# A change to a kernel

A Trainium2 kernel in Tile for eight cores. Each change is traced through the code before it is run; then its result is given, and at the end why.

## The inputs

From the reference program:

~~~python
kernel_name = 'mk_seq_preln_d1_jaxref_r4_3fe075'
~~~

The reference program's inputs, by name, type and shape, before any split over the cores:

~~~text
L0_attn_inputs: bfloat16 [16, 512, 256]
L0_attn_W_qkv: bfloat16 [256, 4096]
L0_attn_W_out: bfloat16 [2048, 256]
L0_ffn_U1: bfloat16 [256, 64]
L0_ffn_V1: bfloat16 [64, 1024]
L0_ffn_b1: bfloat16 [1024]
L0_ffn_U2: bfloat16 [1024, 64]
L0_ffn_V2: bfloat16 [64, 256]
L0_ffn_b2: bfloat16 [256]
~~~

## The kernel

This version passes the check below.

~~~python
import math
import numpy as np
import concourse.bass as bass
import concourse.tile as tile
from concourse import mybir
from concourse.libnrt import PhysicalAddress
from concourse.replica_groups import get_dma_mask_from_physical, logical_to_physical_core_id
FP = mybir.dt.float32
BF = mybir.dt.bfloat16
ACT = mybir.ActivationFunctionType
ALU = mybir.AluOpType
NB, S, D = 2, 512, 256
NH, NKV, HD = 32, 16, 64
NG = 8
EPS = 1e-5
def input_shard_spec():
    return {"L0_attn_inputs": (("core_a", "core_b", "hbm"), None, None)}
def _slopes():
    base = 2.0 ** (-(2.0 ** (-(math.log2(NH) - 3))))
    return (base ** np.arange(1, NH + 1, dtype=np.float32)).astype(np.float32)
def kernel(tc: tile.TileContext, ins: dict, outs: list) -> None:
    nc = tc.nc
    x_in = ins["L0_attn_inputs"]
    wqkv = ins["L0_attn_W_qkv"]
    wout = ins["L0_attn_W_out"]
    out = outs[0]
    slopes = _slopes()
    p = np.arange(128, dtype=np.float32)
    bias_np = np.zeros((128, NH * 4), np.float32)
    for h in range(NH):
        for d in range(4):
            bias_np[:, h * 4 + d] = slopes[h] * (p - 56.0 - 128.0 * d)
    bias_dr = nc.inline_tensor(bias_np, name="alibi_bias_tab")
    cst_dr = nc.inline_tensor(np.eye(128, dtype=np.float32), name="const_tab")
    from contextlib import ExitStack
    with ExitStack() as es:
        cpool = es.enter_context(tc.tile_pool(name="cpool", bufs=1))
        wpool = es.enter_context(tc.tile_pool(name="wpool", bufs=1))
        qkpool = es.enter_context(tc.tile_pool(name="qkpool", bufs=3))
        apool = es.enter_context(tc.tile_pool(name="apool", bufs=1))
        spool = es.enter_context(tc.tile_pool(name="spool", bufs=2))
        ppool = es.enter_context(tc.tile_pool(name="ppool", bufs=4))
        fpool = es.enter_context(tc.tile_pool(name="fpool", bufs=2))
        ps_sc = es.enter_context(tc.tile_pool(name="ps_sc", bufs=2, space=bass.MemoryType.PSUM))
        ps_r = es.enter_context(tc.tile_pool(name="ps_r", bufs=4, space=bass.MemoryType.PSUM))
        x_sb = cpool.tile([128, 8, D], BF, name="x_sb")
        for b in range(2):
            eng = (nc.sync, nc.scalar)[b]
            eng.dma_start(out=x_sb[:, b * 4 : b * 4 + 4, :], in_=x_in[b, :, :].rearrange("(t p) d -> p t d", p=128))
        ident = cpool.tile([128, 128], BF, name="ident")
        nc.gpsimd.dma_start(out=ident[:], in_=cst_dr[:, :])
        btab = cpool.tile([128, NH * 4], FP, name="btab")
        nc.gpsimd.dma_start(out=btab[:], in_=bias_dr[:, :])
        nhalf = cpool.tile([128, 8], FP, name="nhalf")
        nc.gpsimd.memset(nhalf[:], -0.5)
        wq = wpool.tile([128, 4, 2048], BF, name="wq", offset=0)
        wk = wpool.tile([128, 4, 1024], BF, name="wk", offset=16384)
        wv = wpool.tile([128, 4, 1024], BF, name="wv", offset=24576)
        def load_w(dst, n0, n1, c0, eng):
            for half in range(2):
                eng.dma_start(
                    out=dst[64 * half : 64 * half + 64, :, n0:n1],
                    in_=wqkv[:, c0 + n0 : c0 + n1].rearrange("(c p) n -> p c n", p=64),
                )
        load_w(wk, 0, 256, 2048, nc.scalar)
        load_w(wq, 0, 256, 0, nc.sync)
        load_w(wv, 0, 256, 3072, nc.scalar)
        load_w(wq, 256, 2048, 0, nc.sync)
        load_w(wk, 256, 1024, 2048, nc.sync)
        load_w(wv, 256, 1024, 3072, nc.sync)
        wo = cpool.tile([128, 24, D], BF, name="wo")
        for half in range(2):
            nc.sync.dma_start(
                out=wo[64 * half : 64 * half + 64, :, :], in_=wout[0 : 24 * HD, :].rearrange("(h p) n -> p h n", p=64)
            )
        wo2 = cpool.tile([128, 2, 2, D], BF, name="wo2")
        for gg in range(2):
            for s in range(2):
                r0 = (24 + 4 * gg + 2 * s) * HD
                nc.sync.dma_start(
                    out=wo2[64 * s : 64 * s + 64, gg, :, :], in_=wout[r0 : r0 + 2 * HD, :].rearrange("(r p) n -> p r n", p=64)
                )
        u1 = cpool.tile([128, 2, 64], BF, name="u1")
        nc.sync.dma_start(out=u1[:], in_=ins["L0_ffn_U1"][:, :].rearrange("(k p) r -> p k r", p=128))
        v1 = cpool.tile([65, 1024], BF, name="v1")
        nc.sync.dma_start(out=v1[0:64, :], in_=ins["L0_ffn_V1"][:, :])
        nc.sync.dma_start(out=v1[64:65, :], in_=ins["L0_ffn_b1"][:].rearrange("(o n) -> o n", o=1))
        u2 = cpool.tile([128, 8, 64], BF, name="u2")
        nc.sync.dma_start(out=u2[:], in_=ins["L0_ffn_U2"][:, :].rearrange("(f p) r -> p f r", p=128))
        v2 = cpool.tile([65, D], BF, name="v2")
        nc.sync.dma_start(out=v2[0:64, :], in_=ins["L0_ffn_V2"][:, :])
        nc.sync.dma_start(out=v2[64:65, :], in_=ins["L0_ffn_b2"][:].rearrange("(o n) -> o n", o=1))
        def ln(src, ntile, dst, tag):
            mv = spool.tile([128, ntile, 2], FP, name="mv_" + tag)
            for i in range(ntile):
                st = spool.tile([128, 6], FP, name="st_" + tag)
                nc.vector.bn_stats(out=st[:], in_=src(i))
                nc.vector.bn_aggr(out=mv[:, i, :], in_=st[:])
            rs = spool.tile([128, ntile], FP, name="rs_" + tag)
            ve = spool.tile([128, ntile], FP, name="ve_" + tag)
            nc.vector.tensor_scalar(out=ve[:], in0=mv[:, :, 1], scalar1=EPS, scalar2=None, op0=ALU.add)
            nc.gpsimd.tensor_tensor(out=rs[:], in0=ve[:], in1=nhalf[:, 0:ntile], op=ALU.pow)
            for i in range(ntile):
                nc.vector.tensor_scalar(
                    out=dst(i), in0=src(i), scalar1=mv[:, i, 0:1], scalar2=rs[:, i : i + 1],
                    op0=ALU.subtract, op1=ALU.mult,
                )
        xn = cpool.tile([128, 8, D], BF, name="xn")
        xnT = cpool.tile([128, 4, S], BF, name="xnT")
        pt1 = [ps_r.tile([128, 2, S], BF, name="pt%d" % i, tag="rot") for i in range(2)]
        for b in range(2):
            ln(lambda i: x_sb[:, b * 4 + i, :], 4, lambda i: xn[:, b * 4 + i, :], "ln1")
            lo, hi = 64 * b, 64 * b + 64
            for t in range(4):
                for c in range(4):
                    nc.tensor.transpose(
                        out=pt1[c // 2][lo:hi, c % 2, t * 128 : (t + 1) * 128],
                        in_=xn[:, b * 4 + t, c * 64 : c * 64 + 64], identity=ident,
                    )
        nc.vector.tensor_copy(out=xnT[:, 0:2, :], in_=pt1[0][:])
        nc.scalar.copy(out=xnT[:, 2:4, :], in_=pt1[1][:])
        qk, vt, wg = {}, {}, {}
        def reorder(g, lo_eng, hi_eng):
            t = qkpool.tile([128, 4, 3, 2, 64], BF, name="wg", tag="wg", bufs=2)
            wg[g] = t
            kv = wk[64:128, :, g * 128 : (g + 1) * 128].rearrange("p c (s n) -> p c s n", n=64)
            for s in range(2):
                hi_eng(out=t[64:128, :, 2, s, :], in_=kv[:, :, 1 - s, :])
            for s in range(2):
                w = wq[:, :, g * 256 + s * 128 : g * 256 + s * 128 + 128].rearrange("p c (r n) -> p c r n", n=64)
                lo_eng(out=t[0:64, :, 0:2, s, :], in_=w[0:64])
                hi_eng(out=t[64:128, :, 0:2, 1 - s, :], in_=w[64:128])
        def proj_qk(g, r):
            if g not in qk:
                qk[g] = qkpool.tile([128, 3, 2, S], BF, name="qk", tag="qk")
            pb = [ps_r.tile([128, S], FP, name="pqk%d" % i, tag="rot") for i in range(2)]
            def step(c0, c1):
                for c in range(c0, c1):
                    for hf in range(2):
                        lo, hi = 64 * hf, 64 * hf + 64
                        if r == 2 and hf == 0:
                            w = wk[lo:hi, c, g * 128 : (g + 1) * 128]
                        else:
                            w = wg[g][lo:hi, c, r, :, :].rearrange("p s n -> p (s n)")
                        nc.tensor.matmul(pb[hf][:], lhsT=w, rhs=xnT[lo:hi, c, :], start=(c == 0), stop=(c == 3))
            step(0, 2)
            yield
            step(2, 4)
            for hf in range(2):
                eng = nc.scalar.copy if g == 0 and hf == 1 and r != 1 else nc.vector.tensor_copy
                eng(out=qk[g][:, r, hf, :], in_=pb[hf][:])
            yield
        def proj_v(g):
            vt[g] = qkpool.tile([128, 2, 4, 2, 65], BF, name="vt", tag="vt", bufs=4)
            nc.gpsimd.memset(vt[g][:, :, :, :, 64:65], 1.0)
            pb = [ps_r.tile([128, 4, 128], FP, name="pv%d" % i, tag="rot") for i in range(2)]
            def step(t0, t1):
                for t in range(t0, t1):
                    for c in range(4):
                        for hf in range(2):
                            lo, hi = 64 * hf, 64 * hf + 64
                            nc.tensor.matmul(
                                pb[hf][:, t, :], lhsT=xnT[lo:hi, c, t * 128 : (t + 1) * 128],
                                rhs=wv[lo:hi, c, g * 128 : (g + 1) * 128], start=(c == 0), stop=(c == 3),
                            )
            step(0, 2)
            yield
            step(2, 4)
            for hf in range(2):
                nc.vector.tensor_copy(
                    out=vt[g][:, hf, :, :, 0:64], in_=pb[hf][:].rearrange("p t (a n) -> p t a n", n=64)
                )
            yield
        def proj(g):
            yield from proj_qk(g, 2)
            yield from proj_qk(g, 0)
            yield from proj_qk(g, 1)
            yield from proj_v(g)
        def layout(i0, i1):
            spans, idx, o = {}, {}, 0
            for d in range(4):
                js = [j for j in range(4) if i0 <= j + d < i1]
                spans[d] = (o, js)
                for j in js:
                    idx[(j, j + d)] = o
                    o += 1
            return spans, idx
        PIECES = {"full": (0, 4, ((0,), (1,), (2, 3))), "lo": (0, 2, ((0, 1),)), "hi": (2, 4, ((0, 2), (1, 3)))}
        def scores(pt, spec, piece):
            i0, i1, tiles = PIECES[piece]
            spans, _ = layout(i0, i1)
            same = spec[0][3] == spec[1][3]
            for dl in tiles:
                sc = ps_sc.tile([128, 2, S], FP, name="sc", tag="sc")
                off = 0
                parts = []
                for d in dl:
                    o, js = spans[d]
                    for k, j in enumerate(js):
                        for hf in range(2):
                            lo, hi = 64 * hf, 64 * hf + 64
                            g, r, sl, h = spec[hf]
                            nc.tensor.matmul(
                                sc[:, hf, off + k * 128 : off + (k + 1) * 128],
                                lhsT=qk[g][lo:hi, 2, sl, j * 128 : (j + 1) * 128],
                                rhs=qk[g][lo:hi, r, sl, (j + d) * 128 : (j + d + 1) * 128],
                                start=True, stop=True,
                            )
                    parts.append((d, off, o, len(js)))
                    off += len(js) * 128
                for d, po, o, n in parts:
                    for hs in ((slice(0, 2),) if same else (slice(0, 1), slice(1, 2))):
                        h = spec[hs.start][3]
                        nc.scalar.activation(
                            out=pt[:, hs, o : o + n, :],
                            in_=sc[:, hs, po : po + n * 128].rearrange("p s (j q) -> p s j q", q=128),
                            func=ACT.Exp, bias=btab[:, h * 4 + d : h * 4 + d + 1], scale=0.125,
                        )
                    if d == 0:
                        nc.gpsimd.affine_select(
                            out=pt[:, :, o : o + n, :], in_=pt[:, :, o : o + n, :], pattern=[[0, 2], [0, n], [1, 128]],
                            compare_op=ALU.is_ge, fill=0.0, base=0, channel_multiplier=-1,
                        )
                yield
        rl = cpool.tile([128, NH, 2, 4], FP, name="rl")
        def av(pt, s, g, hh, b, odst, piece):
            a = hh // 2
            h = 4 * g + hh
            i0, i1, _ = PIECES[piece]
            ni = i1 - i0
            _, idx = layout(i0, i1)
            u = ps_r.tile([128, ni, 65], FP, name="u", tag="rot")
            for i in range(i0, i1):
                for j in range(i + 1):
                    nc.tensor.matmul(
                        u[:, i - i0, :], lhsT=pt[:, s, idx[(j, i)], :], rhs=vt[g][:, b, j, a, :],
                        start=(j == 0), stop=(j == i),
                    )
            nc.vector.reciprocal(out=rl[:, h, b, i0:i1], in_=u[:, :, 64])
            nc.vector.tensor_tensor(
                out=odst, in0=u[:, :, 0:64], in1=rl[:, h, b, i0:i1].unsqueeze(2).broadcast_to([128, ni, 64]), op=ALU.mult
            )
        att = apool.tile([128, 24, S], BF, name="att")
        att2 = apool.tile([128, 2, 4, S], BF, name="att2")
        yacc = cpool.tile([128, 8, D], FP, name="yacc")
        def outproj_main(tp, k):
            i0 = [b * 4 + 2 * tp for b in range(2)]
            pb = [ps_r.tile([128, 2, D], FP, name="po%d" % i, tag="rot") for i in range(2)]
            for kk in range(2):
                t = 2 * tp + kk
                for h in range(24):
                    for b in range(2):
                        lo, hi = 64 * b, 64 * b + 64
                        nc.tensor.matmul(
                            pb[b][:, kk, :], lhsT=att[lo:hi, h, t * 128 : (t + 1) * 128], rhs=wo[lo:hi, h, :],
                            start=(h == 0), stop=(h == 23),
                        )
                    if h % 8 == 7 and not (kk == 1 and h == 23):
                        yield
            for b in range(2):
                nc.vector.tensor_tensor(
                    out=yacc[:, i0[b] : i0[b] + 2, :], in0=pb[b][:], in1=x_sb[:, i0[b] : i0[b] + 2, :], op=ALU.add
                )
            yield
        def run(gen, n=1):
            for _ in range(n):
                if next(gen, "end") == "end":
                    return
        def chain(gens):
            for x in gens:
                yield from x
        reorder(0, nc.gpsimd.tensor_copy, nc.scalar.copy)
        run(proj_qk(0, 2), 100)
        run(proj_qk(0, 0), 100)
        reorder(1, nc.gpsimd.tensor_copy, nc.gpsimd.tensor_copy)
        fills = chain([proj_qk(0, 1), proj_v(0)] + [proj(g) for g in range(1, NG)])
        nfill = 4 + 8 * (NG - 1)
        done = 0
        pts = {}
        osb = {}
        def av_main(n):
            g, hh = n // 4, n % 4
            if hh == 0:
                osb[g] = spool.tile([128, 4, 4, 2, 64], BF, name="osb", tag="osb")
            for b in range(2):
                av(pts[n], b ^ (hh // 2), g, hh, b, osb[g][:, hh, :, b, :], "full")
            if hh == 3:
                nc.sync.dma_start_transpose(
                    out=att[:, 4 * g : 4 * g + 4, :].rearrange("p h (i q) -> p (h i) q", q=128),
                    in_=osb[g][:].rearrange("p h i b d -> p (h i b d)"),
                )
        for n in range(24):
            g, hh = n // 4, n % 4
            if hh == 0 and g + 2 < NG:
                reorder(g + 2, nc.gpsimd.tensor_copy, nc.gpsimd.tensor_copy)
            a, r = hh // 2, hh % 2
            pts[n] = ppool.tile([128, 2, 10, 128], BF, name="P", tag="P")
            sc = scores(pts[n], [(g, r, a ^ hf, n) for hf in range(2)], "full")
            for k in range(2):
                run(sc)
                want = -(-(2 * n + k + 1) * nfill // 48)
                run(fills, want - done)
                done = want
            run(sc, 2)
            if n > 0:
                av_main(n - 1)
        TOK = {0: (0, 0, 4), 1: (1, 0, 2), 2: (1, 2, 4)}
        NAME = {0: "full", 1: "lo", 2: "hi"}
        def scores_tail(pc, q):
            b = TOK[pc][0]
            gg, r = q // 2, q % 2
            pts[(pc, q)] = ppool.tile([128, 2, 10, 128], BF, name="P", tag="P")
            return scores(
                pts[(pc, q)], [(6 + gg, r, b, 24 + 4 * gg + 2 * (hf ^ b) + r) for hf in range(2)], NAME[pc]
            )
        def av_tail(pc, q):
            b, i0, i1 = TOK[pc]
            ni = i1 - i0
            gg, r = q // 2, q % 2
            o2 = spool.tile([128, ni, 2, 64], BF, name="o2", tag="o2_%d" % ni)
            for s in range(2):
                av(pts[(pc, q)], s ^ b, 6 + gg, 2 * s + r, b, o2[:, :, s, :], NAME[pc])
            dst = att2[:, b, q, i0 * 128 : i1 * 128]
            if q < 3:
                nc.sync.dma_start_transpose(
                    out=dst.rearrange("p (i q) -> p i q", q=128), in_=o2[:].rearrange("p i s d -> p (i s d)")
                )
            else:
                pt = ps_r.tile([128, ni * 128], BF, name="pto", tag="rot")
                for i in range(ni):
                    nc.tensor.transpose(
                        out=pt[:, i * 128 : (i + 1) * 128], in_=o2[:, i, :, :].rearrange("p s d -> p (s d)"), identity=ident
                    )
                nc.vector.tensor_copy(out=dst, in_=pt[:])
        ysb = [fpool.tile([128, TOK[pc][2] - TOK[pc][1], D], BF, name="ysb%d" % pc, bufs=1) for pc in range(3)]
        pTs = {}
        def tail_a(pc):
            b, t0, t1 = TOK[pc]
            nt = t1 - t0
            xn2 = fpool.tile([128, nt, D], BF, name="xn2", tag="xn2_%d" % nt)
            for tp in range(nt // 2):
                po = ps_r.tile([128, 2, D], FP, name="po", tag="rot")
                for kk in range(2):
                    t = t0 + 2 * tp + kk
                    for q in range(4):
                        nc.tensor.matmul(
                            po[:, kk, :], lhsT=att2[:, b, q, t * 128 : (t + 1) * 128], rhs=wo2[:, q // 2, q % 2, :],
                            start=(q == 0), stop=(q == 3),
                        )
                i0 = b * 4 + t0 + 2 * tp
                nc.vector.tensor_tensor(out=yacc[:, i0 : i0 + 2, :], in0=po[:], in1=yacc[:, i0 : i0 + 2, :], op=ALU.add)
                ln(lambda i: yacc[:, i0 + i, :], 2, lambda i: xn2[:, 2 * tp + i, :], "ln2")
                yield
            xT = fpool.tile([128, 2, nt * 128], BF, name="xT", tag="xT%d" % nt)
            pt = ps_r.tile([128, 2, nt, 128], BF, name="pt2", tag="rot")
            for i in range(nt):
                for k in range(2):
                    nc.tensor.transpose(out=pt[:, k, i, :], in_=xn2[:, i, k * 128 : (k + 1) * 128], identity=ident)
            nc.vector.tensor_copy(out=xT[:], in_=pt[:].rearrange("p k i q -> p k (i q)"))
            yield
            pp = ps_r.tile([64, nt * 128], FP, name="pp", tag="rot")
            for k in range(2):
                nc.tensor.matmul(pp[:], lhsT=u1[:, k, :], rhs=xT[:, k, :], start=(k == 0), stop=(k == 1))
            nc.vector.tensor_copy(out=pTs[pc][0:64, :], in_=pp[:])
            yield
        for pc in range(3):
            nt = TOK[pc][2] - TOK[pc][1]
            pTs[pc] = fpool.tile([65, nt * 128], BF, name="pT%d" % pc, bufs=1)
            nc.gpsimd.memset(pTs[pc][64:65, :], 1.0)
        qTs = {}
        for pc in range(3):
            nt = TOK[pc][2] - TOK[pc][1]
            qTs[pc] = fpool.tile([65, nt * 128], BF, name="qT%d" % pc, bufs=1)
            nc.gpsimd.memset(qTs[pc][64:65, :], 1.0)
        def tail_b(pc):
            b, t0, t1 = TOK[pc]
            n = (t1 - t0) * 128
            nf = 1024 // n
            hT = fpool.tile([128, 8, n], BF, name="hT", tag="hT%d" % n, bufs=512 // n)
            for fp in range(8 // nf):
                hp = ps_sc.tile([128, nf, n], FP, name="hp", tag="sc")
                for q in range(nf):
                    f = nf * fp + q
                    nc.tensor.matmul(hp[:, q, :], lhsT=v1[:, f * 128 : (f + 1) * 128], rhs=pTs[pc][:], start=True, stop=True)
                nc.scalar.activation(out=hT[:, nf * fp : nf * fp + nf, :], in_=hp[:], func=ACT.Gelu_apprx_tanh)
                yield
            qp = ps_r.tile([64, n], FP, name="qp", tag="rot")
            for f in range(8):
                nc.tensor.matmul(qp[:], lhsT=u2[:, f, :], rhs=hT[:, f, :], start=(f == 0), stop=(f == 7))
            nc.vector.tensor_copy(out=qTs[pc][0:64, :], in_=qp[:])
            yield
            for tp in range((t1 - t0) // 2):
                yp = ps_r.tile([128, 2, D], FP, name="yp", tag="rot")
                for k in range(2):
                    i = 2 * tp + k
                    nc.tensor.matmul(yp[:, k, :], lhsT=qTs[pc][:, i * 128 : (i + 1) * 128], rhs=v2[:], start=True, stop=True)
                i0 = b * 4 + t0 + 2 * tp
                nc.vector.tensor_tensor(
                    out=ysb[pc][:, 2 * tp : 2 * tp + 2, :], in0=yp[:], in1=yacc[:, i0 : i0 + 2, :], op=ALU.add
                )
            yield
        om = chain(outproj_main(tp, 0) for tp in range(2))
        a0, a1, a2 = (tail_a(pc) for pc in range(3))
        b0, b1, b2 = (tail_b(pc) for pc in range(3))
        plan = {
            (0, 0): [[om], []], (0, 1): [[om], [om, om]], (0, 2): [[om], [om, om]], (0, 3): [[om], [om, om]],
            (1, 0): [[om]], (1, 1): [[om]], (1, 2): [[om]], (1, 3): [[]],
            (2, 0): [[a0], [a0]], (2, 1): [[a1], [a0]], (2, 2): [[a0], [a1]], (2, 3): [[a1], []],
        }
        prev = None
        for pc in range(3):
            for q in range(4):
                sc = scores_tail(pc, q)
                for grp in plan[(pc, q)]:
                    run(sc)
                    for x in grp:
                        run(x)
                run(sc, 4)
                if prev is None:
                    av_main(23)
                else:
                    av_tail(*prev)
                prev = (pc, q)
        run(b0, 2)
        av_tail(2, 3)
        for x in (a2, b0, b0, a2, b1, a2, b1, b2, b0, b2, b1, b0, b1):
            run(x)
        run(b2, 100)
        for x in (om, a0, a1, a2, b0, b1):
            run(x, 100)
        land = [
            wpool.tile([128, 8, TOK[pc][2] - TOK[pc][1], D], BF, name="land%d" % pc, offset=o * 16384 // 2)
            for pc, o in ((0, 0), (1, 2), (2, 3))
        ]
        with tc.collective(replica_groups=[list(range(8))], shared_outs=[x[:] for x in land], sems=3) as cc:
            for arm in tc.SwitchCoreId([mybir.EngineType.Pool, mybir.EngineType.SP], n=128):
                rank = arm.logical % 8
                root_phys = logical_to_physical_core_id(arm.logical - rank, arm.node_id_4)
                if rank == 0:
                    total = 0
                    cc.wait_entry_barrier(synchronizes=[x[:] for x in land])
                    for r in range(1, 8):
                        sp = logical_to_physical_core_id(arm.logical + r, arm.node_id_4)
                        total += bin(get_dma_mask_from_physical(sp, root_phys)).count("1")
                    for pc in range(3):
                        b, t0, t1 = TOK[pc]
                        def dst(r):
                            return out[2 * r + b, t0 * 128 : t1 * 128, :].rearrange("(t p) d -> p t d", p=128)
                        nc.sync.dma_start(out=dst(0), in_=ysb[pc][:])
                        cc.wait_inc(cc.sems[pc], total, acquire=[land[pc][:]])
                        for r in range(1, 8):
                            nc.sync.dma_start(out=dst(r), in_=land[pc][:, r])
                else:
                    pa = PhysicalAddress.from_phys(root_phys, node_id=arm.node_id_4)
                    for pc in range(3):
                        cc.remote_dma(
                            land[pc][:, rank].rearrange("p t d -> p (t d)"), ysb[pc][:].rearrange("p t d -> p (t d)"),
                            remote_sem=cc.sems[pc], pid=pa.pnc, routing_id=pa.rid,
                            dma_engine_mask=get_dma_mask_from_physical(arm.pa.phys, root_phys),
                        )
~~~

## The check

Each version is built for the chip and then run in the instruction-level simulator with its race detector on. The run must end, and the outputs must be finite and agree with the reference within bounds. A version can fail by a data race, a semaphore race, a deadlock, NaN or inf, wrong values, a read of memory that it has not written, or a refusal by the build. The simulator fills memory that was never written with NaN and refuses most reads of bytes that still belong to an earlier tile. Tile gives a tile its slot at its first write; tiles of one tag take their slots in the order in which the code first writes them, while other ready work may be reordered; a deadlock over slots is found when the kernel is built.

## Change 1, to the kernel above

~~~diff
--- before.py
+++ after.py
@@ -90,7 +90,7 @@
         v2 = cpool.tile([65, D], BF, name="v2")
         nc.sync.dma_start(out=v2[0:64, :], in_=ins["L0_ffn_V2"][:, :])
         nc.sync.dma_start(out=v2[64:65, :], in_=ins["L0_ffn_b2"][:].rearrange("(o n) -> o n", o=1))
-        def ln(src, ntile, dst, tag):
+        def ln_stats(src, ntile, tag):
             mv = spool.tile([128, ntile, 2], FP, name="mv_" + tag)
             for i in range(ntile):
                 st = spool.tile([128, 6], FP, name="st_" + tag)
@@ -100,11 +100,15 @@
             ve = spool.tile([128, ntile], FP, name="ve_" + tag)
             nc.vector.tensor_scalar(out=ve[:], in0=mv[:, :, 1], scalar1=EPS, scalar2=None, op0=ALU.add)
             nc.gpsimd.tensor_tensor(out=rs[:], in0=ve[:], in1=nhalf[:, 0:ntile], op=ALU.pow)
+            return mv, rs
+        def ln_apply(src, ntile, dst, mv, rs):
             for i in range(ntile):
                 nc.vector.tensor_scalar(
                     out=dst(i), in0=src(i), scalar1=mv[:, i, 0:1], scalar2=rs[:, i : i + 1],
                     op0=ALU.subtract, op1=ALU.mult,
                 )
+        def ln(src, ntile, dst, tag):
+            ln_apply(src, ntile, dst, *ln_stats(src, ntile, tag))
         xn = cpool.tile([128, 8, D], BF, name="xn")
         xnT = cpool.tile([128, 4, S], BF, name="xnT")
         pt1 = [ps_r.tile([128, 2, S], BF, name="pt%d" % i, tag="rot") for i in range(2)]
@@ -246,17 +250,17 @@
         def outproj_main(tp, k):
             i0 = [b * 4 + 2 * tp for b in range(2)]
             pb = [ps_r.tile([128, 2, D], FP, name="po%d" % i, tag="rot") for i in range(2)]
-            for kk in range(2):
+            for kk, h0, h1 in ((0, 0, 8), (0, 8, 16), (0, 16, 24), (1, 0, 8), (1, 8, 16), (1, 16, 24)):
                 t = 2 * tp + kk
-                for h in range(24):
+                for h in range(h0, h1):
                     for b in range(2):
                         lo, hi = 64 * b, 64 * b + 64
                         nc.tensor.matmul(
                             pb[b][:, kk, :], lhsT=att[lo:hi, h, t * 128 : (t + 1) * 128], rhs=wo[lo:hi, h, :],
                             start=(h == 0), stop=(h == 23),
                         )
-                    if h % 8 == 7 and not (kk == 1 and h == 23):
-                        yield
+                if (kk, h0) != (1, 16):
+                    yield
             for b in range(2):
                 nc.vector.tensor_tensor(
                     out=yacc[:, i0[b] : i0[b] + 2, :], in0=pb[b][:], in1=x_sb[:, i0[b] : i0[b] + 2, :], op=ALU.add
@@ -304,130 +308,149 @@
             run(sc, 2)
             if n > 0:
                 av_main(n - 1)
-        TOK = {0: (0, 0, 4), 1: (1, 0, 2), 2: (1, 2, 4)}
-        NAME = {0: "full", 1: "lo", 2: "hi"}
-        def scores_tail(pc, q):
-            b = TOK[pc][0]
-            gg, r = q // 2, q % 2
-            pts[(pc, q)] = ppool.tile([128, 2, 10, 128], BF, name="P", tag="P")
-            return scores(
-                pts[(pc, q)], [(6 + gg, r, b, 24 + 4 * gg + 2 * (hf ^ b) + r) for hf in range(2)], NAME[pc]
-            )
-        def av_tail(pc, q):
-            b, i0, i1 = TOK[pc]
-            ni = i1 - i0
-            gg, r = q // 2, q % 2
-            o2 = spool.tile([128, ni, 2, 64], BF, name="o2", tag="o2_%d" % ni)
-            for s in range(2):
-                av(pts[(pc, q)], s ^ b, 6 + gg, 2 * s + r, b, o2[:, :, s, :], NAME[pc])
-            dst = att2[:, b, q, i0 * 128 : i1 * 128]
-            if q < 3:
-                nc.sync.dma_start_transpose(
-                    out=dst.rearrange("p (i q) -> p i q", q=128), in_=o2[:].rearrange("p i s d -> p (i s d)")
-                )
-            else:
-                pt = ps_r.tile([128, ni * 128], BF, name="pto", tag="rot")
-                for i in range(ni):
-                    nc.tensor.transpose(
-                        out=pt[:, i * 128 : (i + 1) * 128], in_=o2[:, i, :, :].rearrange("p s d -> p (s d)"), identity=ident
+        E = mybir.EngineType
+        with tc.manual_schedule(engines={E.PE, E.Activation, E.DVE, E.Pool}):
+            TOK = {0: (0, 0, 4), 1: (1, 0, 2), 2: (1, 2, 4)}
+            NAME = {0: "full", 1: "lo", 2: "hi"}
+            def scores_tail(pc, q):
+                b = TOK[pc][0]
+                gg, r = q // 2, q % 2
+                pts[(pc, q)] = ppool.tile([128, 2, 10, 128], BF, name="P", tag="P")
+                return scores(
+                    pts[(pc, q)], [(6 + gg, r, b, 24 + 4 * gg + 2 * (hf ^ b) + r) for hf in range(2)], NAME[pc]
+                )
+            def av_tail(pc, q):
+                b, i0, i1 = TOK[pc]
+                ni = i1 - i0
+                gg, r = q // 2, q % 2
+                o2 = spool.tile([128, ni, 2, 64], BF, name="o2", tag="o2_%d" % ni, bufs=3)
+                for s in range(2):
+                    av(pts[(pc, q)], s ^ b, 6 + gg, 2 * s + r, b, o2[:, :, s, :], NAME[pc])
+                dst = att2[:, b, q, i0 * 128 : i1 * 128]
+                if q < 3:
+                    nc.sync.dma_start_transpose(
+                        out=dst.rearrange("p (i q) -> p i q", q=128), in_=o2[:].rearrange("p i s d -> p (i s d)")
                     )
-                nc.vector.tensor_copy(out=dst, in_=pt[:])
-        ysb = [fpool.tile([128, TOK[pc][2] - TOK[pc][1], D], BF, name="ysb%d" % pc, bufs=1) for pc in range(3)]
-        pTs = {}
-        def tail_a(pc):
-            b, t0, t1 = TOK[pc]
-            nt = t1 - t0
-            xn2 = fpool.tile([128, nt, D], BF, name="xn2", tag="xn2_%d" % nt)
-            for tp in range(nt // 2):
-                po = ps_r.tile([128, 2, D], FP, name="po", tag="rot")
-                for kk in range(2):
-                    t = t0 + 2 * tp + kk
-                    for q in range(4):
-                        nc.tensor.matmul(
-                            po[:, kk, :], lhsT=att2[:, b, q, t * 128 : (t + 1) * 128], rhs=wo2[:, q // 2, q % 2, :],
-                            start=(q == 0), stop=(q == 3),
-                        )
-                i0 = b * 4 + t0 + 2 * tp
-                nc.vector.tensor_tensor(out=yacc[:, i0 : i0 + 2, :], in0=po[:], in1=yacc[:, i0 : i0 + 2, :], op=ALU.add)
-                ln(lambda i: yacc[:, i0 + i, :], 2, lambda i: xn2[:, 2 * tp + i, :], "ln2")
+                else:
+                    pt = ps_r.tile([128, ni * 128], BF, name="pto", tag="rot")
+                    for i in range(ni):
+                        nc.tensor.transpose(
+                            out=pt[:, i * 128 : (i + 1) * 128], in_=o2[:, i, :, :].rearrange("p s d -> p (s d)"), identity=ident
+                        )
+                    nc.vector.tensor_copy(out=dst, in_=pt[:])
+            ysb = [fpool.tile([128, TOK[pc][2] - TOK[pc][1], D], BF, name="ysb%d" % pc, bufs=1) for pc in range(3)]
+            pTs = {}
+            def tail_a(pc):
+                b, t0, t1 = TOK[pc]
+                nt = t1 - t0
+                xn2 = fpool.tile([128, nt, D], BF, name="xn2", tag="xn2_%d" % nt)
+                stats = []
+                for tp in range(nt // 2):
+                    po = ps_r.tile([128, 2, D], FP, name="po", tag="rot")
+                    i0 = b * 4 + t0 + 2 * tp
+                    for kk in range(2):
+                        t = t0 + 2 * tp + kk
+                        for q in range(4):
+                            nc.tensor.matmul(
+                                po[:, kk, :], lhsT=att2[:, b, q, t * 128 : (t + 1) * 128], rhs=wo2[:, q // 2, q % 2, :],
+                                start=(q == 0), stop=(q == 3),
+                            )
+                    for kk in range(2):
+                        nc.vector.tensor_tensor(
+                            out=yacc[:, i0 + kk, :], in0=po[:, kk, :], in1=yacc[:, i0 + kk, :], op=ALU.add
+                        )
+                    stats.append(ln_stats(lambda i: yacc[:, i0 + i, :], 2, "ln2"))
+                    yield
+                for tp in range(nt // 2):
+                    i0 = b * 4 + t0 + 2 * tp
+                    ln_apply(lambda i: yacc[:, i0 + i, :], 2, lambda i: xn2[:, 2 * tp + i, :], *stats[tp])
                 yield
-            xT = fpool.tile([128, 2, nt * 128], BF, name="xT", tag="xT%d" % nt)
-            pt = ps_r.tile([128, 2, nt, 128], BF, name="pt2", tag="rot")
-            for i in range(nt):
+                xT = fpool.tile([128, 2, nt * 128], BF, name="xT", tag="xT%d" % nt)
+                pt = ps_r.tile([128, 2, nt, 128], BF, name="pt2", tag="rot")
+                for i in range(nt):
+                    for k in range(2):
+                        nc.tensor.transpose(out=pt[:, k, i, :], in_=xn2[:, i, k * 128 : (k + 1) * 128], identity=ident)
+                nc.vector.tensor_copy(out=xT[:], in_=pt[:].rearrange("p k i q -> p k (i q)"))
+                yield
+                pp = ps_r.tile([64, nt * 128], FP, name="pp", tag="rot")
                 for k in range(2):
-                    nc.tensor.transpose(out=pt[:, k, i, :], in_=xn2[:, i, k * 128 : (k + 1) * 128], identity=ident)
-            nc.vector.tensor_copy(out=xT[:], in_=pt[:].rearrange("p k i q -> p k (i q)"))
-            yield
-            pp = ps_r.tile([64, nt * 128], FP, name="pp", tag="rot")
-            for k in range(2):
-                nc.tensor.matmul(pp[:], lhsT=u1[:, k, :], rhs=xT[:, k, :], start=(k == 0), stop=(k == 1))
-            nc.vector.tensor_copy(out=pTs[pc][0:64, :], in_=pp[:])
-            yield
-        for pc in range(3):
-            nt = TOK[pc][2] - TOK[pc][1]
-            pTs[pc] = fpool.tile([65, nt * 128], BF, name="pT%d" % pc, bufs=1)
-            nc.gpsimd.memset(pTs[pc][64:65, :], 1.0)
-        qTs = {}
-        for pc in range(3):
-            nt = TOK[pc][2] - TOK[pc][1]
-            qTs[pc] = fpool.tile([65, nt * 128], BF, name="qT%d" % pc, bufs=1)
-            nc.gpsimd.memset(qTs[pc][64:65, :], 1.0)
-        def tail_b(pc):
-            b, t0, t1 = TOK[pc]
-            n = (t1 - t0) * 128
-            nf = 1024 // n
-            hT = fpool.tile([128, 8, n], BF, name="hT", tag="hT%d" % n, bufs=512 // n)
-            for fp in range(8 // nf):
-                hp = ps_sc.tile([128, nf, n], FP, name="hp", tag="sc")
-                for q in range(nf):
-                    f = nf * fp + q
-                    nc.tensor.matmul(hp[:, q, :], lhsT=v1[:, f * 128 : (f + 1) * 128], rhs=pTs[pc][:], start=True, stop=True)
-                nc.scalar.activation(out=hT[:, nf * fp : nf * fp + nf, :], in_=hp[:], func=ACT.Gelu_apprx_tanh)
+                    nc.tensor.matmul(pp[:], lhsT=u1[:, k, :], rhs=xT[:, k, :], start=(k == 0), stop=(k == 1))
+                nc.vector.tensor_copy(out=pTs[pc][0:64, :], in_=pp[:])
                 yield
-            qp = ps_r.tile([64, n], FP, name="qp", tag="rot")
-            for f in range(8):
-                nc.tensor.matmul(qp[:], lhsT=u2[:, f, :], rhs=hT[:, f, :], start=(f == 0), stop=(f == 7))
-            nc.vector.tensor_copy(out=qTs[pc][0:64, :], in_=qp[:])
-            yield
-            for tp in range((t1 - t0) // 2):
-                yp = ps_r.tile([128, 2, D], FP, name="yp", tag="rot")
-                for k in range(2):
-                    i = 2 * tp + k
-                    nc.tensor.matmul(yp[:, k, :], lhsT=qTs[pc][:, i * 128 : (i + 1) * 128], rhs=v2[:], start=True, stop=True)
-                i0 = b * 4 + t0 + 2 * tp
-                nc.vector.tensor_tensor(
-                    out=ysb[pc][:, 2 * tp : 2 * tp + 2, :], in0=yp[:], in1=yacc[:, i0 : i0 + 2, :], op=ALU.add
-                )
-            yield
-        om = chain(outproj_main(tp, 0) for tp in range(2))
-        a0, a1, a2 = (tail_a(pc) for pc in range(3))
-        b0, b1, b2 = (tail_b(pc) for pc in range(3))
-        plan = {
-            (0, 0): [[om], []], (0, 1): [[om], [om, om]], (0, 2): [[om], [om, om]], (0, 3): [[om], [om, om]],
-            (1, 0): [[om]], (1, 1): [[om]], (1, 2): [[om]], (1, 3): [[]],
-            (2, 0): [[a0], [a0]], (2, 1): [[a1], [a0]], (2, 2): [[a0], [a1]], (2, 3): [[a1], []],
-        }
-        prev = None
-        for pc in range(3):
-            for q in range(4):
-                sc = scores_tail(pc, q)
-                for grp in plan[(pc, q)]:
-                    run(sc)
-                    for x in grp:
+            for pc in range(3):
+                nt = TOK[pc][2] - TOK[pc][1]
+                pTs[pc] = fpool.tile([65, nt * 128], BF, name="pT%d" % pc, bufs=1)
+                nc.gpsimd.memset(pTs[pc][64:65, :], 1.0)
+            qTs = {}
+            for pc in range(3):
+                nt = TOK[pc][2] - TOK[pc][1]
+                qTs[pc] = fpool.tile([65, nt * 128], BF, name="qT%d" % pc, bufs=1)
+                nc.gpsimd.memset(qTs[pc][64:65, :], 1.0)
+            def tail_b(pc):
+                b, t0, t1 = TOK[pc]
+                n = (t1 - t0) * 128
+                nf = 1024 // n
+                hT = fpool.tile([128, 8, n], BF, name="hT", tag="hT%d" % n, bufs=512 // n)
+                qp = None
+                for fp in range(8 // nf + 1):
+                    if fp < 8 // nf:
+                        hp = ps_sc.tile([128, nf, n], FP, name="hp", tag="sc")
+                        for q in range(nf):
+                            f = nf * fp + q
+                            nc.tensor.matmul(
+                                hp[:, q, :], lhsT=v1[:, f * 128 : (f + 1) * 128], rhs=pTs[pc][:], start=True, stop=True
+                            )
+                        nc.scalar.activation(out=hT[:, nf * fp : nf * fp + nf, :], in_=hp[:], func=ACT.Gelu_apprx_tanh)
+                        yield
+                    if fp > 0:
+                        if qp is None:
+                            qp = ps_r.tile([64, n], FP, name="qp", tag="rot")
+                        for f in range(nf * (fp - 1), nf * fp):
+                            nc.tensor.matmul(qp[:], lhsT=u2[:, f, :], rhs=hT[:, f, :], start=(f == 0), stop=(f == 7))
+                        if fp == 8 // nf:
+                            nc.vector.tensor_copy(out=qTs[pc][0:64, :], in_=qp[:])
+                        yield
+                for tp in range((t1 - t0) // 2):
+                    yp = ps_r.tile([128, 2, D], FP, name="yp", tag="rot")
+                    for k in range(2):
+                        i = 2 * tp + k
+                        nc.tensor.matmul(yp[:, k, :], lhsT=qTs[pc][:, i * 128 : (i + 1) * 128], rhs=v2[:], start=True, stop=True)
+                    i0 = b * 4 + t0 + 2 * tp
+                    nc.vector.tensor_tensor(
+                        out=ysb[pc][:, 2 * tp : 2 * tp + 2, :], in0=yp[:], in1=yacc[:, i0 : i0 + 2, :], op=ALU.add
+                    )
+                yield
+            om = chain(outproj_main(tp, 0) for tp in range(2))
+            a0, a1, a2 = (tail_a(pc) for pc in range(3))
+            b0, b1, b2 = (tail_b(pc) for pc in range(3))
+            plan = {
+                (0, 0): ((om,), (om,), ()), (0, 1): ((), (om,), ()), (0, 2): ((om,), (om,), ()), (0, 3): ((om,), (om,), (om,)),
+                (1, 0): ((om,), ()), (1, 1): ((om,), ()), (1, 2): ((om,), (a0,)), (1, 3): ((om,), (a0,)),
+                (2, 0): ((), (a0,), (a0,)), (2, 1): ((a0, a1), (b0,), (b0, b0)), (2, 2): ((a1,), (b0, b0, a1), (b0, b0)),
+                (2, 3): ((), (a1, b0), (b0,)),
+            }
+            prev = None
+            for pc in range(3):
+                for q in range(4):
+                    sc = scores_tail(pc, q)
+                    groups = plan[(pc, q)]
+                    for grp in groups[:-1]:
+                        run(sc)
+                        for x in grp:
+                            run(x)
+                    run(sc, 4)
+                    if prev is None:
+                        av_main(23)
+                    else:
+                        av_tail(*prev)
+                    for x in groups[-1]:
                         run(x)
-                run(sc, 4)
-                if prev is None:
-                    av_main(23)
-                else:
-                    av_tail(*prev)
-                prev = (pc, q)
-        run(b0, 2)
-        av_tail(2, 3)
-        for x in (a2, b0, b0, a2, b1, a2, b1, b2, b0, b2, b1, b0, b1):
-            run(x)
-        run(b2, 100)
-        for x in (om, a0, a1, a2, b0, b1):
-            run(x, 100)
+                    prev = (pc, q)
+            av_tail(2, 3)
+            for x in (b1, a2, b1, b1, a2, b1, a2, b1, a2, b2, b2, b2, b2, b2):
+                run(x)
+            for x in (om, a0, a1, a2, b0, b1, b2):
+                run(x, 100)
         land = [
             wpool.tile([128, 8, TOK[pc][2] - TOK[pc][1], D], BF, name="land%d" % pc, offset=o * 16384 // 2)
             for pc, o in ((0, 0), (1, 2), (2, 3))
~~~

### Trace

1. Inventory, in diff order.
 - `ln` is split into `ln_stats` (tags mv, st, rs, ve in `spool`) and `ln_apply`, with `ln` as a wrapper.
 - `outproj_main` replaces its nested loop with six (kk, h0, h1) slices. It touches two `rot` banks, `att`, `wo`, `x_sb`, `yacc`.
 - The tail moves into `tc.manual_schedule(engines={E.PE, E.Activation, E.DVE, E.Pool})`.
 - The o2 tags get `bufs=3`.
 - `tail_a` collects `stats`, splits the `yacc` add per kk, and applies the norm in a later step.
 - `tail_b` interleaves the u2 matmuls, so `qp` (`rot`) lives across yields.
 - `plan`, its driver loop and the closing run list change.

2. `ln` split. `ln_apply(src, ntile, dst, *ln_stats(src, ntile, tag))` binds mv and rs to the last two parameters. The lambdas capturing `i0` and `tp` are called inside the same trip, so late binding does no harm. The LN1 arithmetic is unchanged.

3. `outproj_main`. The slices cover h 0..24 for kk=0 and then kk=1; `start=(h == 0), stop=(h == 23)` fall on the same matmuls. Five yields plus the final one make six steps, so `om` has 12. kk=1's `start` clears bits in the bank that kk=0 shares, but kk=0's group is already complete and its data stays, as the Trainium skill's PSUM page states (bits are cleared, data is not).

4. `om` runs in `plan`: (0,0) 2, (0,1) 1, (0,2) 2, (0,3) 3, then one in each of (1,0)..(1,3). That totals 12. Step 6, the add into `yacc` tiles 0,1,4,5, falls in (0,3). Step 12, tiles 2,3,6,7, falls in the first group of (1,3).

5. Does `om` read `att` before it is written? Steps 1 and 2 in (0,0) read h 0..15, filled by `av_main` up to 15. `av_main(23)` follows and its transpose fills h 20..23. Step 3 (h 16..23) runs in (0,1), after that. Ordered.

6. `a0` (5 steps: two po trips, apply, transpose, pp). Step 1 is the last group of (1,2): it reads `att2[:, 0, 0..3]`, whose last writer `av_tail(0,3)` ran in (1,0), and `yacc` 0..1 from step 6 of `om`. Step 2 is the last group of (1,3): `yacc` 2..3, written by step 12 in that iteration's first group. Steps 3 and 4 fall in (2,0), step 5 in the first group of (2,1). Each read follows its writer.

7. Do the statistics run out of slots? Now mv and rs live from `ln_stats` until `ln_apply`, with `bufs=2`. `a0` takes both slots by (1,3). A third `ln_stats` before `a0`'s apply would block DVE behind itself. The third is `a1` step 1 in (2,1), after `a0` step 3 in (2,0). `a1` applies in (2,2); `a2` comes after the loop. At most two are live. st and ve are transient.

8. `a1` (4 steps) reads `att2[:, 1, q, 0:256]`; `av_tail(1,3)` ran in (2,0), `a1` starts in (2,1). Its steps 2, 3, 4 fall in (2,2), (2,2), (2,3). `a2` starts after `av_tail(2,3)`, so all four q of tokens 256..511 are written; its `yacc` 6..7 come from `om` step 12.

9. `b0`: n=512, nf=2, `fp` runs 0..4. Steps: hp0; hp1; qp f0-1; hp2; qp f2-3; hp3; qp f4-5; qp f6-7 with the copy; output. Nine. Runs: (2,1) 3, (2,2) 4, (2,3) 2. The first follows `a0` step 5, which writes `pTs[0][0:64]`; row 64 comes from the Pool memset. f=0 has `start` and f=7 `stop`; each `hT[:, f]` is read after its Gelu. No other matmul writes `qp`'s bank while it is live.

10. `b1`: nf=4, steps hp0, hp1, qp, qp with copy, output: five, and the list holds five b1. It starts after `a1` step 4. `a2` has four entries, all before the first b2; b2 has five. The final `run(x, 100)` only drains finished generators, so every `ysb` is written before the collective.

11. In-order queues and `rot` (4 slots). With four engines in written order, program order completes if no tag exceeds its slots along it. `om` holds two pb until its add. Beside it come one u, po or pto at a time in emission order, each read by earlier-placed DVE work before more than two would be needed. `om` ends in (1,3), before `qp` first appears in (2,1). From then on `qp` holds one slot; u, po, pto, pt2, pp and yp use the others, each evacuated in its own step. `b0`'s `qp` is copied before `b1`'s starts. Maximum held across a yield: two. No circular wait.

12. `sc` (2 slots of two banks): each score tile or hp is filled and read by ACT within one step, so mixing them keeps zero tiles held between steps. The P tag holds the current and previous tile, two of four. hT512 has one user, hT256 two users for two slots; xn2 and xT likewise fit.

13. Score generators: pc 0 has three tiles and `run(sc)` twice then up to four; pc 1 has one; pc 2 has two. `run(sc, 4)` always finishes, so every P is complete before its `av_tail` in the next iteration.

14. Space. cpool 4096+256+512+32+12288+2048+256+2048+1024+512+4096+4096+1024+8192 = 40480. wpool 32768. qkpool 6144+18432+8320 = 32896. apool 32768. spool: osb 8192, o2 3·1024+3·512 = 4608, small tiles about 512 at 32-byte padding: 13312. ppool 20480. fpool 4096+6144+6144+4096+16384 = 36864. Sum 209568. The SBUF page gives about 208 KiB usable, 212992. Some 3.4 KB stays free; the change added 1536 bytes.

15. The split add reads `po[:, 0, :]` while kk=1 shares the bank. Both matmul groups are emitted before either add, and dependencies within one PSUM tile are tracked by bank, so DVE does not meet a PE write there. Each add names only its own `yacc` tile, and the stats read both afterwards.

16. DMA transposes stay on `nc.sync`, outside the fixed engines. PE waits for `att2` through tracked tiles, and the transposes depend only on earlier DVE writes into o2. A third o2 slot only relaxes that. How `manual_schedule` is implemented is not printed; the verdict takes it as fixing written order on the named engines.

17. Weighing: operand shapes and engines are those used before, and no read precedes its writer. The riskiest new access is the delayed `ln_apply` holding both mv/rs slots. It is closed by `(2, 0): ((), (a0,), (a0,))`, which places it before `a1`'s statistics. Next is `qp` across yields, closed by `om` having ended. The forecast is a pass, with residual risk in the unseen scheduling context and the narrow SBUF margin.

Verdict before the run: it passes the check (chance of passing: 86 in 100).

### Result

The version passed the check.

## Why change 1 passed

A near version read memory that it had not written, or went out of bounds:

~~~text
concourse.bass_interp.WorkerFailure: Worker process crashed during simulation: 1 (exit code 1), 2 (exit code 1), 3 (exit code 1), 4 (exit code 1), 5 (exit code 1), 6 (exit code 1), 7 (exit code 1), 8 (exit code 1)
Worker 1 raised RuntimeError: Attempt to read data for sbuf tensor yacc_246 (id: 38) accessed memory that's uninitialized
(The other workers' errors are in this exception's `raised`, and on stderr.)
~~~

From that version to this one:

~~~diff
--- before.py
+++ after.py
@@ -426,6 +426,6 @@
             plan = {
                 (0, 0): ((om,), (om,), ()), (0, 1): ((), (om,), ()), (0, 2): ((om,), (om,), ()), (0, 3): ((om,), (om,), (om,)),
-                (1, 0): ((om,), ()), (1, 1): ((om,), (a0,)), (1, 2): ((om,), (a0,)), (1, 3): ((om,), (a0,)),
-                (2, 0): ((a0,), (a0,), ()), (2, 1): ((b0, a1), (b0,), (b0, b0)), (2, 2): ((a1,), (b0, b0, a1), (b0, b0)),
+                (1, 0): ((om,), ()), (1, 1): ((om,), ()), (1, 2): ((om,), (a0,)), (1, 3): ((om,), (a0,)),
+                (2, 0): ((), (a0,), (a0,)), (2, 1): ((a0, a1), (b0,), (b0, b0)), (2, 2): ((a1,), (b0, b0, a1), (b0, b0)),
                 (2, 3): ((), (a1, b0), (b0,)),
             }
~~~

The easiest place to break is the order in which `tail_a(0)` meets `outproj_main`. `yacc` is first written by `outproj_main`, whose two adds per `tp` come only in its sixth step. `tail_a` then reads `yacc[:, i0 + kk, :]` as `in1`. With both generators driven by `plan`, a read traced before its writer has nothing to depend on.

`om` has 12 steps, and `plan` spends 2, 1, 2 and 3 of them in (0,0) to (0,3), then one in each of (1,0) to (1,3). Step 6, which writes tiles 0, 1, 4 and 5, falls in (0,3). Step 12, which writes tiles 2, 3, 6 and 7, falls in the first group of (1,3).

Here `(1, 2): ((om,), (a0,)), (1, 3): ((om,), (a0,))` puts `a0` step 1 (tiles 0 and 1) after step 6, and `a0` step 2 (tiles 2 and 3) in the last group of (1,3), after step 12.

The near version had `(1, 1): ((om,), (a0,))`, so `a0` step 2 ran in (1,2), when `om` had done only 11 steps. Tiles 2 and 3 were unwritten, which matches "sbuf tensor yacc_246 ... uninitialized". The message names only the tensor; by the count, those tiles are the only part of `yacc` that any step of the near plan reads before its writer.

The trace in hindsight. Step 6 decided it, resting on the counts of step 4: `a0` step 2 reads `yacc` tiles 2 and 3, "written by step 12 in that iteration's first group". That is the near version's exact fault, and it is closed there. Recounted: `om` 12 steps, `a0` 5, `b0` 9, the SBUF sum 209568 bytes.

One clause is false, without effect on the verdict: step 17 says that operand shapes are those used before, but the add in `tail_a` went from one [128, 2, 256] operation on `po[:]` to two [128, 256] operations on `po[:, kk, :]`, as step 15 itself treats it. 

Step 17 ranks the mv/rs slots and `qp` as the riskiest accesses; the near version shows that the `yacc` order was the one that broke. Step 16 rested on `manual_schedule`, whose code is not printed, and step 14 on a margin of about 3,300 bytes. The result settles that this build fits, that no slot cycle was found, and that the check saw no unwritten read. It settles nothing about the chip (not run).

To carry over. When a plan interleaves generators by hand, number each generator's steps and check that the step that first writes a buffer, here `om` step 12 for half of `yacc`, is traced before the consumer step that reads those same tiles.
